# A change to a kernel

A Trainium2 kernel in raw Bass for eight cores. Each change is traced through the code before it is run; then its result is given, and at the end why.

## The inputs

From the reference program:

~~~python
kernel_name = 'mk_xattn_seq_d4_seqx_r8_9e0278'
~~~

The reference program's inputs, by name, type and shape, before any split over the cores:

~~~text
x: float32 [4, 512, 128]
ctx_1024: float32 [4, 154, 128]
L0_xattn_w_qkv: float32 [128, 384]
L0_xattn_b_qkv: float32 [384]
L0_xattn_w_ckv: float32 [128, 256]
L0_xattn_b_ckv: float32 [256]
L0_xattn_g1: float32 [128]
L0_xattn_be1: float32 [128]
L0_xattn_g2: float32 [128]
L0_xattn_be2: float32 [128]
L0_xattn_gf: float32 [128]
L0_xattn_bf: float32 [128]
L0_xattn_w1: float32 [128, 512]
L0_xattn_b1: float32 [512]
L0_xattn_w2: float32 [512, 128]
L0_xattn_b2: float32 [128]
L1_xattn_Wq1: float32 [128, 128]
L1_xattn_Wkv1: float32 [128, 256]
L1_xattn_Wo1: float32 [128, 128]
L1_xattn_bo1: float32 [128]
L1_xattn_Wq2: float32 [128, 128]
L1_xattn_Wkv2: float32 [128, 256]
L1_xattn_Wo2: float32 [128, 128]
L1_xattn_bo2: float32 [128]
L1_xattn_Wff1: float32 [128, 1024]
L1_xattn_bff1: float32 [1024]
L1_xattn_Wff2: float32 [512, 128]
L1_xattn_bff2: float32 [128]
L1_xattn_ln1_s: float32 [128]
L1_xattn_ln1_b: float32 [128]
L1_xattn_ln2_s: float32 [128]
L1_xattn_ln2_b: float32 [128]
L1_xattn_ln3_s: float32 [128]
L1_xattn_ln3_b: float32 [128]
L2_xattn_wq_m: float32 [128, 128]
L2_xattn_bq_m: float32 [128]
L2_xattn_wk_m: float32 [128, 128]
L2_xattn_bk_m: float32 [128]
L2_xattn_wv_m: float32 [128, 128]
L2_xattn_bv_m: float32 [128]
L2_xattn_g_m: float32 [128]
L2_xattn_b_m: float32 [128]
L2_xattn_wq_c: float32 [128, 128]
L2_xattn_bq_c: float32 [128]
L2_xattn_wk_c: float32 [128, 128]
L2_xattn_bk_c: float32 [128]
L2_xattn_wv_c: float32 [128, 128]
L2_xattn_bv_c: float32 [128]
L2_xattn_g_c: float32 [128]
L2_xattn_b_c: float32 [128]
L2_xattn_f0_w: float32 [128, 128]
L2_xattn_f0_b: float32 [128]
L2_xattn_f1_w: float32 [128, 128]
L2_xattn_f1_b: float32 [128]
L2_xattn_g_d: float32 [128]
L2_xattn_b_d: float32 [128]
L3_xattn_Wq: float32 [128, 128]
L3_xattn_Wk: float32 [128, 128]
L3_xattn_Wv: float32 [128, 128]
~~~

## The kernel

This version passes the check below. Parts that the changes do not touch are left out, as marked.

~~~python
from contextlib import ExitStack
import concourse.bass as bass
from concourse import mybir
F32 = mybir.dt.float32
BF16 = mybir.dt.bfloat16
ALU = mybir.AluOpType
ACT = mybir.ActivationFunctionType
AX = mybir.AxisListType
CORES = 8
P = 128
B, T, D = 4, 512, 128
SHARE = CORES // B
HALVES = 2
HT = T // HALVES
TPH = HT // P
NT = T // P
OT = T // SHARE // P
S = 154
SB = S - P
KB = 32
H, DH = 16, 8
PAIRS = H // 2
GROUPS = H // 4
TERMS = 6
KR = TERMS * DH
TILE_ROWS = 64
NEG = 2
HR = NEG + KR
STACK = TILE_ROWS + HR
ONES = 1.0019378662109375
FC = 4
EPS = 1e-5
MASKED = -1.0e30
CAUSAL, SELF, CROSS = 0, 1, 2
HEAD_SCALE = {CAUSAL: float(DH) ** -0.5, SELF: 0.125, CROSS: 0.125}
ROUNDS = 3 * HALVES * GROUPS
Q_RUNS = ((0, 3, 0, True), (3, 2, 1, True), (5, 1, 2, True))
K_RUNS = ((5, 1, 0, False), (3, 2, 0, False), (0, 3, 0, False))
BOUNCED = 16 * len(Q_RUNS)
# ... lines 40 to 45 stand in the diff
    ("L0_xattn_b_qkv", 3), ("L0_xattn_g1", 1), ("L0_xattn_be1", 1), ("L0_xattn_b_ckv", 2),
    ("L0_xattn_gf", 1), ("L0_xattn_bf", 1), ("L0_xattn_b1", 4),
    ("L1_xattn_ln1_s", 1), ("L1_xattn_ln1_b", 1), ("L1_xattn_ln2_s", 1), ("L1_xattn_ln2_b", 1),
# ... lines 49 to 52 left out
ALL_ROWS = sum(n for _, n in COLUMNS)
# ... lines 54 to 77 left out
def round_of(c):
    return c // (HALVES * GROUPS), c // GROUPS % HALVES, c % GROUPS
def key_tiles(c):
    a, hf, _ = round_of(c)
# ... lines 82 to 85 left out
    a, hf, _ = round_of(c)
# ... lines 87 to 98 left out
    a, hf, _ = round_of(c)
# ... lines 100 to 102 left out
def diagonal(c, kt):
    a, hf, _ = round_of(c)
    return a == CAUSAL and kt not in ("A", "B") and kt >= TPH * hf
# ... lines 106 to 111 left out
TABLE_STAY = 3.0
TABLE_OF = {"ST": "exp", "gate": "exp", "hid": "gelu"}
# ... lines 114 to 132 stand in the diff
PE_LATENCY = 0.15
DMA_TIME = 2.8
def plan():
    jobs = {}
    def mm(n, count=1, fp32=True):
        return ("PE", count * (0.005 + n / (592 if fp32 else 2390)))
    def act(n, count=1, columns=0):
        return ("ACT", count * (0.14 + 0.095 * columns + n / 1215))
    def dve(n, count=1):
        return ("DVE", count * (0.1 + n / 960))
    def dve_sb(n, count=1):
        return ("DVE", count * (0.19 + n / 960))
    def pool(n, count=1):
        return ("POOL", count * (0.15 + n / 500))
    def add(job, bank, stages, deps, lag=0.0):
        merged = []
        for engine, cost in stages:
            if merged and merged[-1][0] == engine:
                cost += merged.pop()[1]
            merged.append((engine, cost))
        jobs[job] = (bank, merged, [d for d in deps if d], lag)
    def norm(k, t, src, affine=True):
        add(("stats", k, t), None, [("DVE", 0.74), ("POOL", 0.56 + SEM_HOP)], [src])
        add(("hat", k, t), None, [dve_sb(P, 2 if affine else 1), ("DVE", SEM_HOP)], [("stats", k, t)])
        return ("hat", k, t)
    def tiles_of(hf):
        return range(TPH * hf, TPH * hf + TPH)
    def split(key, n, extra):
# ... lines 161 to 167 stand in the diff
            return None
        add(("mid", *key), None, [dve_sb(n, 2), ("DVE", SEM_HOP), ("SP", 1.5)], [key], 2.2)
        add(("stk", *key), None, [("SP", 0.9)],
            [("mid", *key), ("qzero", HALVES * key[1] + key[2]) if key[0] == "q" else
             ("ones", *key)], 3.2)
        return ("stk", *key)
    for name, there in (("rows", 3.0), ("x0", 3.1), ("x1", 5.8), ("w0", 6.0), ("ctx", 7.0), ("w1", 7.5), ("mask", 8.0),
                        ("bc0", 8.5)):
# ... lines 176 to 188 stand in the diff
            if hf:
                jobs[("stats", 0, t)][2].append(("hat", 0, TPH - 1))
                jobs[n][2].append(("sel", "k", CAUSAL, 0, 0))
            add(("turn", 0, t), "R", [mm(P, 0.55), act(P, 1, 2)], [n, ("col",)])
        turned = [("turn", 0, t) for t in tiles_of(hf)]
        for what in "qk":
# ... lines 195 to 203 left out
    for hf in range(HALVES):
        outs = [[("out", GROUPS * (HALVES * a + hf) + g) for g in range(GROUPS)] for a in range(3)]
        for t in tiles_of(hf):
            add(("att", t), None, [dve(P)], outs[CAUSAL])
            norm(1, t, ("att", t))
# ... lines 209 to 215 stand in the diff
            add(("turn", 3, t), "R", [mm(P, 0.55), act(P, 1, 2)], [("hat", 3, t)])
        turned = [("turn", 3, t) for t in tiles_of(hf)]
        split(("k", SELF, hf), HT, turned)
# ... lines 219 to 227 left out
        for t in tiles_of(hf):
            add(("turn", 12, t), "R", [mm(P, 0.55), act(P)], outs[CROSS])
            add(("wo", CROSS, t), "R", [mm(D), dve(P)], [("turn", 12, t), ("bias", "bo2", t)])
# ... lines 231 to 238 stand in the diff
            add(("kd", t), "R", [mm(P), act(P)], [("turn", 7, t)])
            add(("vd", t), "R", [mm(P), dve(P)], [("turn", 7, t), ("kd", t)])
# ... lines 241 to 257 left out
            add(("pv", a, t), "R", [mm(D, 4 if a == "m" else 2), dve_sb(P), ("DVE", 0.1 + SEM_HOP)], [("pt", a, t)])
# ... lines 259 to 275 left out
    for c in range(ROUNDS):
        a, hf, g = round_of(c)
# ... lines 278 to 295 left out
        add(("nm", c), "R", ([dve(8)] if joined(c) else []) + [("POOL", 0.67 + 2 * SEM_HOP), ("PE", 0.17), act(2 * HT, 2)], units)
        before = ("ST", c - 1, key_tiles(c - 1)[-1]) if c else None
        pv = ("acc", c - 1) if c else None
# ... lines 299 to 309 stand in the diff
        add(("acc", c), None, [act(HT)], [pv, ("out", c - 2) if c >= 2 else None])
        add(("out", c), "R", [mm(P, 1.05), ("DVE", 0.25 + SEM_HOP)], [("acc", c)])
    followers = {j: [] for j in jobs}
    for j, (_, _, deps, _) in jobs.items():
        for d in deps:
            followers[d].append(j)
    rank = {}
    def way(j):
        if (j, 0) not in rank:
            _, stages, _, lag = jobs[j]
            rest = lag + max((way(f) for f in followers[j]), default=0.0)
            for i in reversed(range(len(stages))):
                rest += stages[i][1] + SEM_HOP
                rank[(j, i)] = rest
# ... lines 324 to 330 stand in the diff
    order = {e: [] for e in ENGINES}
    fillers = {}
    for job in jobs:
# ... lines 334 to 336 left out
    waiting = {j: len(set(d)) for j, (_, _, d, _) in jobs.items()}
    ready = {(j, 0): 0.0 for j in jobs if not waiting[j]}
    tiled, table = False, "exp"
    while ready:
        options = []
        for (j, i), at in ready.items():
# ... lines 343 to 349 left out
        first = min(options, key=lambda o: o[0])
        _, e, j, i, unit = max((o for o in options if o[1] == first[1] and o[0] <= first[0] + SLACK),
                               key=lambda o: rank[(o[2], o[3])] - 4 * (o[0] - first[0])
                               - STAY * (o[1] == "PE" and small_tiles(o[2]) != tiled)
                               - TABLE_STAY * (o[1] == "ACT" and TABLE_OF.get(o[2][0], table) != table))
# ... lines 355 to 388 left out
def four_cross_attention_blocks(nc: bass.Bass, out: bass.AP, x_in, ctx_in, mask_in, rows_in, bc_in, weights_in):
    ORDER, BANK_OF, _, _, FILLERS = plan()
    nth = {}
    for engine in ENGINES:
        seen = {}
        for job in ORDER[engine]:
            seen[job[0]] = seen.get(job[0], 0) + 1
            nth[(engine, job)] = seen[job[0]]
    with ExitStack() as ctx:
        def sb(name, shape, dt=F32):
            return ctx.enter_context(nc.sbuf_tensor(name, shape, dt))
        def sem(name):
            return ctx.enter_context(nc.semaphore(name))
        x = sb("x", [P, NT, D])
# ... lines 403 to 419 stand in the diff
        q_stack = sb("q_stack", [P, 3 * HALVES, H, HT], BF16)
        k_stack = sb("k_stack", [P, 2, PAIRS, T], BF16)
        kc_stack = sb("kc_stack", [P, 2, PAIRS, S], BF16)
# ... lines 423 to 428 left out
        raw = sb("raw", [P, 12, HT])
        parts = sb("parts", [P, 12, 3, HT], BF16)
# ... lines 431 to 433 left out
        nm = sb("nm", [P, ROUNDS, TPH, 4, NEG], BF16)
# ... lines 435 to 455 left out
        ident32 = sb("ident32", [P, KB], BF16)
        lin_s = late[:, 1].rearrange("p (n m t) -> p n m t", n=2, m=FC)
# ... lines 458 to 468 left out
        c0, at_col = 0, {}
# ... lines 470 to 473 left out
        def colv(name, i=0):
            return col[:, at_col[name] + i:at_col[name] + i + 1]
# ... lines 476 to 484 left out
        def tile_cols(t):
            return slice(P * t, P * t + P)
        def tiles_of(hf):
            return range(TPH * hf, TPH * hf + TPH)
# ... lines 489 to 494 stand in the diff
            return slice(HT * hf, HT * hf + HT)
        filled = {u: sem("bank_filled_" + u) for u in BANKS}
# ... lines 497 to 499 left out
        mask_loaded = sem("mask_loaded")
        rows_loaded = sem("rows_loaded")
        bc_loaded = [sem(f"bc_loaded{i}") for i in range(len(BROADCAST_SETS) - 1)]
# ... lines 503 to 508 stand in the diff
        q_bias_ready = sem("q_bias_ready")
        head_cols = sem("head_cols")
        picks_set = sem("picks_set")
# ... lines 512 to 518 stand in the diff
        op_no = {key: i for i, key in enumerate(OPERANDS)}
        lead_ready = [sem(f"lead_ready{i}") for i in range(len(OPERANDS))]
        mid_ready = [sem(f"mid_ready{i}") for i in range(len(OPERANDS))]
# ... lines 522 to 525 left out
        nm_step = sem("nm_step")
# ... lines 527 to 538 left out
        tanh_ready = sem("tanh_ready")
        gated = sem("gated")
# ... lines 541 to 549 left out
        turn = {}
        for job in ORDER["PE"]:
# ... lines 552 to 554 left out
        def claim(pe, key):
            u, n = turn[key]
            if n > 1:
                pe.wait_ge(freed[u], n - 1)
            return bank(u)
        def await_bank(eng, key):
            u, n = turn[key]
            eng.wait_ge(filled[u], n)
            return bank(u)
        def fills(key):
            return filled[turn[key][0]]
        def frees(key):
            return freed[turn[key][0]]
        def await_taken(eng, key):
            u, n = turn[key]
            eng.wait_ge(freed[u], n)
# ... lines 571 to 584 left out
        for i, (c, kt) in enumerate(STEPS):
            reads[i] = sum(k != key_tiles(r)[-1] for r, k in STEPS[0:i + 1])
        def slot(c, kt):
            return E[:, step_no[(c, kt)] % SLOTS]
# ... lines 589 to 614 left out
        def pe_turn(pe, job):
# ... lines 616 to 623 left out
            src = xo if k in (8, 9, 10) else x if k == 7 else tm
# ... lines 625 to 671 left out
        def pe_scores_for_max(pe, job):
# ... lines 673 to 685 left out
            kc = kc_stack[0:STACK, min(a, 1), h // 2, :]
# ... lines 687 to 703 left out
            mm.then_inc(fills(job), 1)
        def pe_turn_max(pe, job):
            c = job[1]
            pe.wait_ge(nm_ready, nth[("POOL", job)])
# ... lines 708 to 715 left out
            mm.then_inc(fills(job), 1)
        def pe_shifted_scores(pe, job):
            _, c, kt = job
            a, hf, g = round_of(c)
            l = min(a, 1)
# ... lines 721 to 727 stand in the diff
                if kt == "B":
                    mm = pe.matmul(ps[KB * j:KB * j + KB, 0:HT], kc_stack[0:STACK, l, h // 2, S - KB:S], q,
# ... lines 730 to 738 stand in the diff
            a, hf, g = round_of(c)
            l = min(a, 1)
            e = slot(c, kt)
            first, last = kt == key_tiles(c)[0], kt == key_tiles(c)[-1]
            if first:
                claim(pe, ("acc", c))
                if a != CROSS:
                    for b in range(hf + 1) if a == CAUSAL else range(HALVES):
                        await_taken(pe, ("v", a, b))
# ... lines 748 to 753 stand in the diff
                h = 4 * g + j
                o = ps[KB * j:KB * j + DH + 1, q0:HT]
                if kt == "B":
# ... lines 757 to 764 left out
        def pe_hidden(pe, job):
            what, t = job
# ... lines 767 to 777 stand in the diff
        def pe_ffn_out(pe, job):
            _, l, t = job
            w = pe_weight(pe, "L1_xattn_Wff2" if l else "L0_xattn_w2")
            if l:
                pe.wait_ge(hidden_ready, nth[("DVE", ("gate", t))])
            else:
                await_taken(pe, ("hid", t))
# ... lines 785 to 788 left out
            mm.then_inc(fills(job), 1)
        def pe_token_major(pe, job, src, w):
            pe.matmul(claim(pe, job)[:, 0:D], src, w, start=True, stop=True).then_inc(fills(job), 1)
        def pe_feature_major(pe, job, w, src):
            ps = claim(pe, job)
            pe.matmul(ps[:, 0:src.shape[-1]], w, src, start=True, stop=True).then_inc(fills(job), 1)
# ... lines 795 to 808 left out
        def pe_turn_probs(pe, job):
# ... lines 810 to 815 left out
            mm.then_inc(fills(job), 1)
        def pe_one_head_values(pe, job):
# ... lines 818 to 828 left out
            mm.then_inc(fills(job), 1)
# ... lines 830 to 833 left out
        def pe_job(pe, job):
            what = job[0]
            if job in FILLERS and job in turn:
                pe_keep_busy(pe, job)
# ... lines 838 to 844 stand in the diff
                pe.transpose(ps[:, 0:P], ctx_a[:, :], ident[:, :])
                pe.transpose(ps[:, P:S], ctx_b[:, :], ident[0:SB, 0:SB]).then_inc(fills(job), 1)
# ... lines 847 to 899 left out
                for key in [("turn", 7, i) for i in tiles_of(t)] if a == "m" else [("turn", 8 if a == "c" else 10, t)]:
# ... lines 901 to 906 left out
            elif what == "vx":
# ... lines 908 to 911 left out
                pe.matmul(ps[0:SB, D:2 * D], ctx_t[:, P:S], w, start=True, stop=True).then_inc(fills(job), 1)
# ... lines 913 to 923 left out
            elif what == "h2":
# ... lines 925 to 928 left out
                pe.matmul(ps[:, 0:D], qd[:, own(t)], w, start=True, stop=True).then_inc(fills(job), 1)
# ... lines 930 to 934 left out
        IDN = ACT.Identity
        GAINS = {0: ("L0_xattn_g1", "L0_xattn_be1"), 2: ("L0_xattn_gf", "L0_xattn_bf"),
# ... lines 937 to 943 stand in the diff
                act_fetch(act, TABLE_AFTER[job[0:-1]])
        def act_fetch(act, function):
            o = next(free_columns)
# ... lines 947 to 957 left out
        def act_turn(act, job):
            _, k, t = job
            ps = await_bank(act, job)[:, 0:P]
            if k in GAINS:
                if k == 0:
                    await_taken(act, ("col",))
# ... lines 964 to 977 left out
        def act_job(act, job):
# ... lines 979 to 984 left out
            elif what == "ctxT":
                ps = await_bank(act, job)
                act.copy(ctx_t[:, :], ps[:, 0:S]).then_inc(frees(job), 1)
# ... lines 988 to 995 left out
            elif what == "kc":
                if job[1] == 0:
                    await_taken(act, ("col",))
                act_lead(act, job, 1.0, 0.0 if job[1] else colv("L0_xattn_b_ckv"))
            elif what == "sel":
                key, g = job[1:-1], job[-1]
                ps = await_bank(act, job)[0:STACK]
                act.wait_ge(head_cols, 2)
                if key[0] == "q":
                    for par in range(2):
                        i = act.mul(q_stack[0:STACK, HALVES * key[1] + key[2], 4 * g + par:4 * g + 4:2, :],
                                    ps.rearrange("p (i t) -> p i t", i=2), own_head[0:STACK, par:par + 1])
                else:
# ... lines 1009 to 1014 stand in the diff
                for r in (0, TILE_ROWS):
                    i = act.copy(q_stack[r:r + NEG, HALVES * a + hf, 4 * g + r // TILE_ROWS:4 * g + 4:2, :],
                                 ps.bitcast(BF16)[r:r + NEG, 0:2 * HT].rearrange("p (i t) -> p i t", i=2))
                i.then_inc(frees(job), 1)
            elif what == "ST":
                _, c, kt = job
                ps = await_bank(act, job)
# ... lines 1022 to 1028 left out
                r.then_inc(frees(job), 1)
            elif what == "acc":
                c = job[1]
                ps = await_bank(act, job)
                if c >= 2:
                    await_bank(act, ("out", c - 2))
                act.copy(acc_s[:, c % 2, :], ps[:, 0:HT]).then_inc(frees(job), 1)
                await_taken(act, job)
# ... lines 1037 to 1069 stand in the diff
            elif what == "qd":
                _, a, t = job
                ps = await_bank(act, job)
                if a == "m":
                    act.wait_ge(colx_ready, COLX)
                act.activation(qd[:, own(t)], ps[:, 0:P], IDN,
                               bias=0.0 if a == "d" else colx[:, 1 + "mc".index(a):2 + "mc".index(a)],
                               scale=float(D) ** -0.5 if a == "d" else 0.125).then_inc(frees(job), 1)
            elif what == "kx":
                a = job[1]
                ps = await_bank(act, job)
                act.activation(kx[a][:, :], ps[:, 0:S], IDN,
                               bias=colv("L2_xattn_bk_c") if a == "c" else 0.0).then_inc(frees(job), 1)
            elif what == "Sd":
                _, a, t = job
                act.wait_ge(dmaxed, nth[("DVE", job)])
                ps = await_bank(act, job)
                act.activation(probs[:, t, 0:KEYS[a]], ps[:, 0:KEYS[a]], ACT.Exp,
                               bias=nmx[:, t:t + 1], accum_out=rsum[:, t:t + 1]).then_inc(frees(job), 1)
            elif what == "pt":
                _, a, t = job
                ps = await_bank(act, job).rearrange("p (k n) -> p k n", k=NT)
# ... lines 1092 to 1096 left out
                r.then_inc(frees(job), 1)
            elif what == "h1":
                ps = await_bank(act, job)
                act.activation(qd[:, own(job[1])], ps[:, 0:P], ACT.Gelu, bias=colv("L2_xattn_f0_b"))\
                   .then_inc(frees(job), 1)
            elif what == "h2":
                t = job[1]
                act.wait_ge(h2_biased, nth[("DVE", job)])
# ... lines 1105 to 1111 stand in the diff
            load_broadcasts(act, 0)
            for job in ORDER["ACT"]:
# ... lines 1114 to 1120 left out
        def dve_stats(dve, job):
            _, k, t = job
            src = norm_src(k, t)
            if k == 0:
                dve.wait_ge(x_loaded[t // TPH], 16)
            elif k == 1:
                dve.wait_ge(x_attended, nth[("DVE", ("att", t))])
            elif k in (2, 7, 9):
                await_hat(dve, k - 1, t)
            elif k == 3:
                await_taken(dve, ("ffn", 0, t))
            elif k in (4, 5):
                await_taken(dve, ("wo", SELF if k == 4 else CROSS, t))
            elif k in (6, 8):
                await_taken(dve, ("pv", "m" if k == 6 else "c", t))
# ... lines 1136 to 1144 left out
        def dve_hat(dve, job):
            _, k, t = job
            src = norm_src(k, t)
# ... lines 1148 to 1154 left out
            mid = (tm if k == 1 else t1)[:, t, :]
# ... lines 1156 to 1168 left out
        def dve_unit_max(dve, job):
# ... lines 1170 to 1172 left out
            if what == "ctx":
                w = 1 if joined(c) else 0
                o, src = mx[:, c, w, :, j], ps[:, 0:TPH * S].rearrange("p (t s) -> p t s", s=S)
            elif what == "half":
                o, src = mx[:, c, i, :, j], ps.rearrange("p (t s) -> p t s", s=HT)
            else:
                m = T if a == SELF else (TPH * hf + i + 1) * P + (S if what == "both" else 0)
                o, src = mx[:, c, 0, i, j:j + 1], ps[:, 0:m]
            dve.tensor_reduce(o, src, AX.X, ALU.max).then_inc(frees(job), 1)
        def dve_values(dve, job):
# ... lines 1183 to 1185 left out
            if a == CAUSAL:
                dve.wait_ge(bc_loaded[0], 16)
                bias = bcv("L0_xattn_b_qkv").rearrange("p (h d) -> p h d", d=DH).unsqueeze(1)
# ... lines 1189 to 1192 left out
        def dve_context_values(dve, job):
# ... lines 1194 to 1196 left out
            bias = bcv("L0_xattn_b_ckv")
            o, src = vc_a[:, l, :, 0:DH], ps[:, 0:D].rearrange("p (h d) -> p h d", d=DH)
# ... lines 1199 to 1202 left out
            src = ps[:, D:2 * D].rearrange("p (g j d) -> p g j d", g=GROUPS, d=DH)
# ... lines 1204 to 1219 left out
        def dve_job(dve, job):
            what = job[0]
            if what == "v_ones":
# ... lines 1223 to 1229 left out
                for buf in (v_self, vc_a, vc_b):
                    dve.memset(buf[:], 1.0).then_inc(v_ones, 1)
                dve.wait_ge(v_ones, 3)
            elif what == "sels":
                dve.memset(picks[:], 0.0).then_inc(picks_begun, 1)
                dve.wait_ge(consts, 5)
                with nc.allow_low_precision("one of the four terms is 1, the others are 0"):
                    dve.tensor_reduce(ident32[:, :], identb.rearrange("p (b m) -> p m b", m=KB), AX.X, ALU.max)\
                       .then_inc(picks_begun, 1)
                dve.wait_ge(picks_begun, 2)
                src = ident32.rearrange("p (i par r) -> p i par r", i=2, r=DH)
                for side, slots in enumerate((Q_SLOTS, K_SLOTS)):
                    rows_of = picks[:, side].rearrange("p k i (par m) -> p k i par m", par=2)
                    for term in range(3):
                        for k in slots[term]:
                            i = dve.tensor_copy(rows_of[:, term, :, :, NEG + k:NEG + k + KR - TERMS + 1:TERMS], src)
                i.then_inc(picks_set, 1)
# ... lines 1247 to 1252 stand in the diff
                dve_hat(dve, job)
            elif what == "v":
                dve_values(dve, job)
            elif what in ("q", "k", "kc"):
# ... lines 1257 to 1260 left out
                bias = {("k", CAUSAL): ("L0_xattn_b_qkv", 1), ("kc", 0): ("L0_xattn_b_ckv", 0)}.get(job[0:2])
# ... lines 1262 to 1267 left out
                else:
                    i = dve.tensor_tensor(rest, rest if what == "q" else ps, lead, ALU.subtract)
                i.then_inc(frees(job), 1)
# ... lines 1271 to 1278 stand in the diff
            elif what == "sel":
                key, g = job[1:-1], job[-1]
                n = S if key[0] == "kc" else HT
                ps = await_bank(dve, job)[0:STACK, 0:2 * n].rearrange("p (i t) -> p i t", i=2)
# ... lines 1283 to 1285 left out
                dve.tensor_scalar(o, ps, neg_rows[0:STACK, :], None, ALU.add).then_inc(frees(job), 1)
# ... lines 1287 to 1294 left out
            elif what == "out":
# ... lines 1296 to 1298 left out
                ps = await_bank(dve, job)[:, 0:HT].rearrange("p (t j e) -> p t j e", t=TPH, e=KB)
# ... lines 1300 to 1302 left out
                dve.tensor_tensor(o, ps[:, :, :, 0:DH],
                                  rden[:, n % 2].unsqueeze(3).to_broadcast([P, TPH, 4, DH]), ALU.mult)\
                   .then_inc(frees(job), 1)
            elif what == "att":
                t = job[1]
                for g in range(GROUPS):
                    await_taken(dve, ("out", GROUPS * (t // TPH) + g))
# ... lines 1310 to 1312 left out
            elif what == "wo":
                dve_residual(dve, job, "bo1" if job[1] == SELF else "bo2", job[2])
            elif what == "gate":
# ... lines 1316 to 1328 stand in the diff
            elif what == "vd":
                ps = await_bank(dve, job)[:, 0:D]
                dve.tensor_tensor(vd[:, job[1], :], ps, bcv("L2_xattn_bv_m"), ALU.add).then_inc(frees(job), 1)
            elif what == "own":
                dve.tensor_copy(xo[:, job[1], :], await_bank(dve, job)[:, 0:D]).then_inc(frees(job), 1)
            elif what == "vx":
                a = job[1]
                ps = await_bank(dve, job)
# ... lines 1337 to 1342 left out
                r.then_inc(frees(job), 1)
            elif what == "Sd":
                _, a, t = job
                ps = await_bank(dve, job)
                dve.tensor_reduce(nmx[:, t:t + 1], ps[:, 0:KEYS[a]], AX.X, ALU.max, negate=True).then_inc(dmaxed, 1)
            elif what == "pv":
# ... lines 1349 to 1351 left out
                dve.wait_ge(rinv_ready, nth[("DVE", job)])
# ... lines 1353 to 1367 left out
        def pool_bias(pool, job):
# ... lines 1369 to 1376 left out
            else:
                await_taken(pool, {"bo1": ("ffn", 0, t), "bo2": ("wo", SELF, t), "bff2": ("wo", CROSS, t)}[key])
            o, src = (xob, xo) if key in "mc" else (xb, x)
            pool.tensor_tensor(o[:, t, :], src[:, t, :], bcv(BIASES[key]), ALU.add).then_inc(x_biased, 1)
        def pool_job(pool, job):
            what = job[0]
            if what == "ones":
                if nth[("POOL", job)] == 1:
                    await_taken(pool, ("sel", "kc", 0, 0))
                if job[1] == "k":
                    buf = k_stack[0:TILE_ROWS + NEG, job[2], :, cols(job[3])]
                else:
                    buf = kc_stack[0:TILE_ROWS + NEG, job[2]]
                pool.memset(buf.bitcast(F32), ONES).then_inc(ones_rows, 1)
            elif what == "qzero":
                if nth[("POOL", job)] == 1:
                    await_taken(pool, ("sel", "kc", 0, 0))
                pool.memset(q_stack[0:STACK, job[1]].rearrange("p a t -> p (a t)").bitcast(F32), 0.0)\
# ... lines 1395 to 1405 stand in the diff
                pool.tensor_tensor(rs[:, t:t + 1], ve[:, t:t + 1], nhalf[:, 0:1], ALU.pow).then_inc(rstd_ready, 1)
            elif what == "bias":
                pool_bias(pool, job)
            elif what == "nm":
                c = job[1]
                n = nth[("POOL", job)]
                if joined(c):
                    pool.wait_ge(max_joined, nth[("DVE", job)])
# ... lines 1414 to 1416 left out
                pool.tensor_scalar(hi, m, -1.0, None, ALU.mult).then_inc(nm_step, 1)
# ... lines 1418 to 1420 left out
                pool.tensor_scalar(lo, r, -1.0, None, ALU.mult).then_inc(nm_ready, 1)
        @block.gpsimd
        def _(pool):
            pool.memset(ident[:, :], 0.0).then_inc(consts, 1)
            pool.memset(identb[:, :], 0.0).then_inc(consts, 1)
# ... lines 1426 to 1446 left out
        def sp_job(sp, job):
            what = job[0]
# ... lines 1449 to 1454 stand in the diff
            elif what == "mid":
                key = job[1:]
# ... lines 1457 to 1459 left out
                for slot0, n, part, same in Q_RUNS if key[0] == "q" else K_RUNS:
                    sp.wait_ge((lead_ready, mid_ready, parts_ready)[part if same else n - 1][o], 1)
                    src = parts[:, o, part:part + (1 if same else n), 0:m]
                    sp.dma_start(dram[:, slot0:slot0 + n, :], src.to_broadcast([P, n, m]) if same else src)\
                      .then_inc(bounced[o], 16)
            elif what == "stk":
# ... lines 1466 to 1468 left out
                if key[0] == "q":
                    sp.wait_ge(q_zeroed, nth[("POOL", ("qzero", HALVES * key[1] + key[2]))])
                else:
                    sp.wait_ge(ones_rows, nth[("POOL", ("ones", *key))])
                sp.wait_ge(bounced[o], BOUNCED)
                src = dram.rearrange("(pr par r) k t -> par (r k) pr t", par=2, r=DH)
                for par in range(2):
                    sp.dma_start(stack(par), src[par]).then_inc(stacked[o], 16)
# ... lines 1477 to 1499 left out
def kernel(**inputs):
# ... lines 1501 to 1504 left out
    rows = np.concatenate([a[name][0:n * P].reshape(n, P) for name, n in COLUMNS])
# ... lines 1506 to 1511 left out
    for core in range(CORES):
        b, s = divmod(core, SHARE)
        token = np.arange(T) ^ s
        mask = np.where(token[None, 0:P] <= token[0:P, None], np.float32(0), np.float32(MASKED))
# ... lines 1516 to 1520 left out
    for core in range(CORES):
# ... lines 1522 to 1524 left out
~~~

## The check

Each version is built for the chip and then run in the instruction-level simulator with its race detector on. The run must end, and the outputs must be finite and agree with the reference within bounds. A version can fail by a data race, a semaphore race, a deadlock, NaN or inf, wrong values, a read of memory that it has not written, or a refusal by the build. The simulator fills memory that was never written with NaN and refuses most reads of bytes that still belong to an earlier tile.

## Change 1, to the kernel above

~~~diff
--- before.py
+++ after.py
@@ -40,6 +40,7 @@
 STACKED = 16 * 2
 SLOTS = 6
 PICKED = (("q", 0, 0), ("k", 0, 0), ("kc", 0), ("k", 1, 1), ("q", 2, 1))
+CAST_BY_ACT = (("q", 0, 0), ("k", 0, 0), ("kc", 0))
 Q_SLOTS = ((0, 1, 2), (3, 4), (5,))
 K_SLOTS = ((0, 3, 5), (1, 4), (2,))
 COLUMNS = [
@@ -114,19 +115,13 @@
 STAY = 2.0
 def small_tiles(job):
     return job[0] in ("PV", "nm", "vc", "sel") or job[0] == "ST" and job[2] == "B"
-def first_half_chain(job):
+AHEAD = {
+}
+def group_of(job):
     what = job[0]
-    if what in ("acc", "out"):
-        return round_of(job[1])[1] == 0
-    if what in ("mid", "stk"):
-        job = job[1:]
-    if what == "sel":
-        return False
-    if job[0] in ("q", "k", "v"):
-        return job[2] == 0 and job[1] in (SELF, CROSS)
-    return (what in ("att", "hid", "ffn", "wo", "gate", "lin") or what == "bias" and job[1] not in ("m", "c")
-            or what in ("stats", "hat", "turn") and job[1] in (1, 2, 3, 4, 5, 7, 11, 12)) and job[-1] < TPH
-FIRST_HALF_AHEAD = 4.0
+    if what in ("S", "nm", "ST", "PV", "acc", "out"):
+        return (what, *round_of(job[1])[0:2])
+    return job[0:4] if what in ("sel", "mid", "stk") else job
 ROTATING = ("R0", "R1", "R2")
 PAIRED = ("A", "B")
 SEM_HOP = 0.07
@@ -161,7 +156,7 @@
         add(key, "ACC" if key == ("q", CAUSAL, 0) else "R",
             [mm(n), act(n, 2 if key[:2] == ("q", CAUSAL) else 1), dve(n)], extra)
         if key in PICKED:
-            add(("mid", *key), None, [dve_sb(n, 2), ("DVE", SEM_HOP)], [key])
+            add(("mid", *key), None, ([act(n)] if key in CAST_BY_ACT else [dve_sb(n)]) + [dve_sb(n), ("DVE", SEM_HOP)], [key])
             for g in range(GROUPS):
                 copy = [act(2 * HT, 2)] if key[0] == "q" else [act(2 * n)] if key == ("k", SELF, 1) else [dve(2 * n)]
                 add(("sel", *key, g), "R", [mm(n, 6, False)] + copy, [("mid", *key), ("sels",)])
@@ -176,13 +171,15 @@
         add(("load", name), None, [("LOAD_" + name, there)], [])
     add(("later",), None, [("SP", 1.4)], [("mid", "k", CAUSAL, 0), ("mid", "kc", 0)], 16.0)
     add(("mask",), None, [dve(P)], [("load", "mask")])
+    add(("kept",), "R", [mm(P, 0.55), dve(P)], [("load", "mask"), ("nm", 0)])
     add(("v_ones",), None, [("DVE", 1.8)], [("hat", 0, TPH - 1)])
     add(("sels",), None, [("DVE", 2.0)], [])
     for key, time, after in ((("k", CAUSAL, 1), 0.9, ("sel", "kc", 0, 0)), (("k", SELF, 0), 0.9, ("nm", 0)), (("kc", 1), 0.6, ("nm", 0))):
         add(("ones", *key), None, [("POOL", time)], [after])
     for i in range(1, 3 * HALVES - 1):
         add(("qzero", i), None, [("POOL", 1.8)], [("nm", i - 1) if i > 1 else ("sel", "kc", 0, 0)])
-    add(("col",), "R", [mm(P, 1, False), act(36), act(1), pool(4, 4)], [("load", "rows")])
+    add(("col",), "R", [mm(P, 1, False), act(36), act(1), pool(1, 2)], [("load", "rows")])
+    add(("split",), None, [pool(P, 6), ("POOL", 5 * SEM_HOP)], [("nm", 0), ("later",)])
     for hf in range(HALVES):
         for t in tiles_of(hf):
             n = norm(0, t, ("load", f"x{hf}"), False)
@@ -209,7 +206,7 @@
             norm(2, t, ("hat", 1, t), False)
             add(("bias", "b2", t), None, [pool(P)], [("hat", 2, t)])
             add(("turn", 2, t), "R", [mm(P, 0.55), act(P, 1, 2)], [("hat", 2, t)])
-            add(("hid", t), "R", [mm(P, 4), act(P, 4, 1)], [("turn", 2, t)])
+            add(("hid", t), "R", [mm(FC * P, 1, False), mm(P, 4), act(FC * P)], [("turn", 2, t), ("split",)])
             add(("ffn", 0, t), "R", [mm(D, 4), dve(P)], [("hid", t), ("bias", "b2", t)])
             add(("bias", "bo1", t), None, [pool(P)], [("ffn", 0, t)])
             norm(3, t, ("ffn", 0, t), False)
@@ -231,8 +228,8 @@
             add(("bias", "bff2", t), None, [pool(P)], [("wo", CROSS, t)])
             norm(5, t, ("wo", CROSS, t), False)
             add(("turn", 5, t), "R", [mm(P, 0.55), act(P, 1, 2)], [("hat", 5, t)])
-            add(("lin", t), "R", [mm(P, 4), act(P, 4, 1)], [("turn", 5, t)])
-            add(("gate", t), "AB", [mm(P, 4), act(P, 2, 1), act(P, 2, 1), dve(P, 4), dve_sb(FC * P), ("DVE", SEM_HOP)],
+            add(("lin", t), "R", [mm(FC * P, 1, False), mm(P, 4), act(FC * P)], [("turn", 5, t)])
+            add(("gate", t), "AB", [mm(2 * P, 2, False), mm(P, 4), act(2 * P, 2), dve(2 * P, 2), dve_sb(FC * P), ("DVE", SEM_HOP)],
                 [("turn", 5, t), ("lin", t)])
             add(("ffn", 1, t), "R", [mm(D, 4), dve(P)], [("gate", t), ("bias", "bff2", t)])
             add(("turn", 7, t), "R", [mm(P, 0.55), act(P)], [("ffn", 1, t)])
@@ -299,11 +296,13 @@
         for i, kt in enumerate(key_tiles(c)):
             n = HT - first_query(c, kt)
             columns = n if kt == "B" else 4 * n
-            add(("ST", c, kt), "AB", [mm(n + P * diagonal(c, kt), 1 if kt == "B" else 4, False), act(columns)], [("nm", c), before,
+            add(("ST", c, kt), "AB", [mm(n, 1 if kt == "B" else 4, False), act(columns)], [("nm", c), before,
                 ("PV", *steps[steps.index((c, kt)) - SLOTS]) if steps.index((c, kt)) >= SLOTS else None])
             before = ("ST", c, kt)
+            if diagonal(c, kt):
+                add(("cut", c, kt), None, [dve_sb(4 * P)], [before, ("kept",)])
             add(("PV", c, kt), "ACC" if i == 0 else None, [("PE", 0.01 + n / 592)],
-                [before, pv] + ([("v", a, hf), ("v", a, 0)] if a == CAUSAL else
+                [("cut", c, kt) if diagonal(c, kt) else before, pv] + ([("v", a, hf), ("v", a, 0)] if a == CAUSAL else
                                 [("v", a, 0), ("v", a, 1)] if a == SELF else [])
                 + ([("vc", min(a, 1))] if a != SELF else []))
             pv = ("PV", c, kt)
@@ -324,7 +323,7 @@
         return rank[(j, 0)]
     for j in jobs:
         way(j)
-    rank = {(j, i): r + FIRST_HALF_AHEAD * first_half_chain(j) for (j, i), r in rank.items()}
+    rank = {(j, i): r + AHEAD.get(group_of(j), 0.0) for (j, i), r in rank.items()}
     clock = {e: 0.0 for e in ENGINES}
     free = {u: 0.0 for u in ROTATING + PAIRED + ("ACC",)}
     done, banks, busy = {}, {}, {e: 0.0 for e in ENGINES}
@@ -403,17 +402,20 @@
         tm = sb("tm", [P, NT, D])
         xb = sb("xb", [P, NT, D])
         fm = sb("fm", [P, T])
-        rows = sb("rows", [ALL_ROWS, P])
+        rows = sb("rows", [3 * KB, P])
+        row_rest = sb("row_rest", [3 * KB, P])
+        row_terms = sb("row_terms", [3 * KB, P], BF16)
         col = sb("col", [P, ALL_ROWS])
-        colx = sb("colx", [P, 3 + 2 * FC])
+        colx = sb("colx", [P, 3])
         bc = sb("bc", [P, len(BROADCASTS), D])
         wsets = [sb(f"wset{i}", [P, n]) for i, n in enumerate(SET_COLUMNS)]
         ident = sb("ident", [P, P])
         identb = sb("identb", [P, P], BF16)
         maskf = sb("maskf", [P, P])
         maskb = sb("maskb", [P, P], BF16)
+        kept = sb("kept", [P, P])
         nhalf = sb("nhalf", [P, TPH])
-        unused = sb("unused", [P, 6])
+        unused = sb("unused", [P, 12])
         ctx_a = sb("ctx_a", [P, D])
         ctx_b = sb("ctx_b", [SB, D])
         ctx_t = sb("ctx_t", [P, S])
@@ -489,6 +491,10 @@
         def gate_cols(ps, m):
             o = (m // (FC // 2)) * 512 + m % (FC // 2) * P
             return ps[:, o:o + P]
+        def gate_bank(ps, i):
+            return ps[:, 512 * i:512 * i + FC // 2 * P].rearrange("p (m t) -> p m t", t=P)
+        def gate_half_of(buf, i):
+            return buf[:, FC // 2 * i:FC // 2 * (i + 1), :]
         def hidden(t):
             return hid0[:, t // TPH, :, tile_cols(t % TPH)]
         def cols(hf):
@@ -503,6 +509,7 @@
         w_loaded = [sem(f"w_loaded{i}") for i in range(len(WEIGHT_SETS))]
         consts = sem("consts")
         mask_ready = sem("mask_ready")
+        cut_done = sem("cut_done")
         ones_rows = sem("ones_rows")
         q_zeroed = sem("q_zeroed")
         picks_begun = sem("picks_begun")
@@ -512,7 +519,9 @@
         v_ones = sem("v_ones")
         vc_cleared = sem("vc_cleared")
         colx_ready = sem("colx_ready")
-        COLX = 4
+        COLX = 2
+        rows_again = sem("rows_again")
+        rows_split = sem("rows_split")
         OPERANDS = ([("k", a, h) for a in (CAUSAL, SELF) for h in range(HALVES)]
                     + [("q", a, h) for a in (CAUSAL, SELF, CROSS) for h in range(HALVES)]
                     + [("kc", l) for l in range(2)])
@@ -721,7 +730,6 @@
             await_taken(pe, ("nm", c))
             ps = claim(pe, job)
             q0 = first_query(c, kt)
-            masked = diagonal(c, kt)
             for j in range(4):
                 h = 4 * g + j
                 q = q_stack[0:STACK, HALVES * a + hf, h, q0:HT]
@@ -730,9 +738,7 @@
                                    start=True, stop=True, tile_position=(0, KB * j), skip_group_check=True)
                     continue
                 k = kc_stack[0:STACK, l, h // 2, 0:P] if kt == "A" else k_stack[0:STACK, a, h // 2, kt * P:(kt + 1) * P]
-                mm = pe.matmul(ps[:, j * HT:j * HT + HT - q0], k, q, start=True, stop=not masked)
-                if masked:
-                    mm = pe.matmul(ps[:, j * HT:j * HT + P], maskb[:, :], identb[:, :], start=False, stop=True)
+                mm = pe.matmul(ps[:, j * HT:j * HT + HT - q0], k, q, start=True, stop=True)
             mm.then_inc(fills(job), 1)
         def pe_weighted_values(pe, job):
             _, c, kt = job
@@ -748,6 +754,8 @@
                 if a != SELF:
                     pe.wait_ge(vc_cleared, 4 * nth[("DVE", ("vc", l))])
             await_taken(pe, ("ST", c, kt))
+            if diagonal(c, kt):
+                pe.wait_ge(cut_done, nth[("DVE", ("cut", c, kt))])
             ps = bank("ACC")
             q0 = first_query(c, kt)
             for j in range(4):
@@ -767,11 +775,21 @@
             name, k, first = {"hid": ("L0_xattn_w1", 2, 0), "gate": ("L1_xattn_Wff1", 5, FC),
                               "lin": ("L1_xattn_Wff1", 5, 0)}[what]
             w = pe_weight(pe, name)
+            pe.wait_ge(picks_begun, 2)
+            pe.wait_ge(rows_split, 6)
+            ps = claim(pe, job)
+            bias = at_col["L0_xattn_b1" if what == "hid" else "L1_xattn_bff1"] + first
+            n = FC // 2 if what == "gate" else FC
+            for m in range(0, FC, n):
+                o = 512 * (m // n)
+                which = ident32[0:3 * KB, bias + m:bias + m + n].unsqueeze(2).to_broadcast([3 * KB, n, P])
+                pe.matmul(ps[:, o:o + n * P].rearrange("p (m t) -> p m t", m=n), row_terms[:, :], which,
+                          start=True, stop=False)
             await_taken(pe, ("turn", k, t))
-            ps = claim(pe, job)
             for m in range(FC):
                 mm = pe.matmul(gate_cols(ps, m) if what == "gate" else ps[:, m * P:(m + 1) * P],
-                               w[:, (first + m) * P:(first + m + 1) * P], fm[:, tile_cols(t)], start=True, stop=True)
+                               w[:, (first + m) * P:(first + m + 1) * P], fm[:, tile_cols(t)],
+                               start=False, stop=(m % n == n - 1))
                 if what == "gate" and m == FC // 2 - 1:
                     mm.then_inc(gate_half, 1)
             mm.then_inc(fills(job), 1)
@@ -838,7 +856,11 @@
             if what == "col":
                 pe.wait_ge(rows_loaded, 16)
                 ps = claim(pe, job)
-                pe.transpose(ps[:, 0:ALL_ROWS], rows[:, :], ident[0:ALL_ROWS, 0:ALL_ROWS]).then_inc(fills(job), 1)
+                pe.transpose(ps[:, 0:ALL_ROWS], rows[0:ALL_ROWS, :], ident[0:ALL_ROWS, 0:ALL_ROWS]).then_inc(fills(job), 1)
+            elif what == "kept":
+                pe.wait_ge(mask_loaded, 16)
+                ps = claim(pe, job)
+                pe.transpose(ps[:, 0:P], maskf[:, :], ident[:, :]).then_inc(fills(job), 1)
             elif what == "ctxT":
                 pe.wait_ge(ctx_loaded, 32)
                 ps = claim(pe, job)
@@ -937,7 +959,7 @@
                  3: ("L1_xattn_ln1_s", "L1_xattn_ln1_b"), 4: ("L1_xattn_ln2_s", "L1_xattn_ln2_b"),
                  5: ("L1_xattn_ln3_s", "L1_xattn_ln3_b")}
         TABLE_AFTER = {("pt", "c"): ACT.Gelu, ("h2",): ACT.Exp}
-        free_columns = iter(range(6))
+        free_columns = iter(range(12))
         def act_fetch_for_next(act, job):
             if job[0:-1] in TABLE_AFTER and all(ORDER["ACT"].index(job) >= ORDER["ACT"].index((*job[0:-1], t))
                                                 for t in range(OT)):
@@ -1009,6 +1031,11 @@
                     i = act.activation(k_stack[0:STACK, key[1], 2 * g:2 * g + 2, cols(key[2])],
                                        ps.rearrange("p (i t) -> p i t", i=2), IDN, bias=neg_rows[0:STACK, :])
                 i.then_inc(frees(job), 1)
+            elif what == "mid":
+                o = op_no[job[1:]]
+                m = S if job[1] == "kc" else HT
+                await_taken(act, job[1:])
+                act.copy(parts[:, o, 1, 0:m], raw[:, o, 0:m]).then_inc(mid_ready[o], 1)
             elif what == "nm":
                 ps = await_bank(act, job)
                 a, hf, g = round_of(job[1])
@@ -1037,33 +1064,26 @@
                 act.sem_inc(acc_copied, 1)
             elif what == "hid":
                 t = job[1]
-                ps = await_bank(act, job)
-                for m in range(FC):
-                    r = act.activation(hidden(t)[:, m, :], ps[:, m * P:(m + 1) * P], ACT.Gelu,
-                                       bias=colv("L0_xattn_b1", m))
-                r.then_inc(frees(job), 1)
+                ps = await_bank(act, job).rearrange("p (m t) -> p m t", m=FC)
+                act.activation(hidden(t), ps, ACT.Gelu).then_inc(frees(job), 1)
                 if table_to_fetch(job) == ACT.Exp:
                     act_fetch(act, ACT.Exp)
             elif what == "lin":
                 t = job[1]
-                act.wait_ge(colx_ready, COLX)
                 of_slot = [j[1] for j in ORDER["ACT"] if j[0] == "lin" and j[1] % 2 == t % 2]
                 if of_slot.index(t) > 0:
                     act.wait_ge(hidden_ready, nth[("DVE", ("gate", of_slot[of_slot.index(t) - 1]))])
-                ps = await_bank(act, job)
-                for m in range(FC):
-                    i = act.activation(lin_s[:, t % 2, m, :], ps[:, m * P:(m + 1) * P], IDN,
-                                       bias=colx[:, 3 + FC + m:4 + FC + m], scale=0.5)
-                i.then_inc(frees(job), 1)
+                ps = await_bank(act, job).rearrange("p (m t) -> p m t", m=FC)
+                act.mul(lin_s[:, t % 2], ps, 0.5).then_inc(frees(job), 1)
             elif what == "gate":
                 t = job[1]
                 act.wait_ge(gate_half, nth[("PE", job)])
                 ps = bank(turn[job][0])
-                for m in range(FC):
-                    if m == FC // 2:
+                for i in range(2):
+                    if i:
                         await_bank(act, job)
-                    act.activation(hidden(t)[:, m, :], gate_cols(ps, m), ACT.Tanh,
-                                   bias=colx[:, 3 + m:4 + m], scale=0.851).then_inc(tanh_ready, 1)
+                    act.activation(gate_half_of(hidden(t), i), gate_bank(ps, i), ACT.Tanh, scale=0.851)\
+                       .then_inc(tanh_ready, 1)
             elif what == "kd":
                 ps = await_bank(act, job)
                 act.activation(kd[:, tile_cols(job[1])], ps[:, 0:P], IDN, bias=colv("L2_xattn_bk_m")).then_inc(frees(job), 1)
@@ -1105,7 +1125,7 @@
                 act.activation(to[:, t, :], to[:, t, :], ACT.Gelu).then_inc(h2_ready, 1)
         @block.scalar
         def _(act):
-            act.dma_start(rows[:, :], rows_in).then_inc(rows_loaded, 16)
+            act.dma_start(rows[0:ALL_ROWS, :], rows_in).then_inc(rows_loaded, 16)
             load_weights(act, 0)
             load_weights(act, 1)
             act.dma_start(maskf[:, :], mask_in).then_inc(mask_loaded, 16)
@@ -1247,6 +1267,15 @@
             elif what == "mask":
                 dve.wait_ge(mask_loaded, 16)
                 dve.tensor_copy(maskb[:, :], maskf[:, :]).then_inc(mask_ready, 1)
+            elif what == "kept":
+                ps = await_bank(dve, job)
+                dve.tensor_scalar(kept[:, :], ps[:, 0:P], 0.0, 3.0e38, ALU.is_equal, ALU.mult).then_inc(frees(job), 1)
+            elif what == "cut":
+                _, c, kt = job
+                await_taken(dve, ("kept",))
+                await_taken(dve, ("ST", c, kt))
+                e = slot(c, kt)[:, :, 0:P]
+                dve.tensor_tensor(e, e, kept[:, :].unsqueeze(1).to_broadcast([P, 4, P]), ALU.min).then_inc(cut_done, 1)
             elif what == "stats":
                 dve_stats(dve, job)
             elif what == "hat":
@@ -1271,8 +1300,9 @@
             elif what == "mid":
                 o = op_no[job[1:]]
                 m = S if job[1] == "kc" else HT
-                await_taken(dve, job[1:])
-                dve.tensor_copy(parts[:, o, 1, 0:m], raw[:, o, 0:m]).then_inc(mid_ready[o], 1)
+                if job[1:] not in CAST_BY_ACT:
+                    await_taken(dve, job[1:])
+                    dve.tensor_copy(parts[:, o, 1, 0:m], raw[:, o, 0:m]).then_inc(mid_ready[o], 1)
                 dve.wait_ge(mid_ready[o], 1)
                 dve.tensor_tensor(parts[:, o, 2, 0:m], raw[:, o, 0:m], parts[:, o, 1, 0:m], ALU.subtract)\
                     .then_inc(parts_ready[o], 1)
@@ -1316,13 +1346,11 @@
                 t, n = job[1], nth[("DVE", job)]
                 await_taken(dve, ("lin", t))
                 ps = bank(turn[job][0])
-                for m in range(FC):
-                    if m % (FC // 2) == 0:
-                        dve.wait_ge(tanh_ready, FC * (nth[("ACT", job)] - 1) + m + FC // 2)
-                    dve.scalar_tensor_tensor(out=lin_s[:, t % 2, m, :], in0=gate_cols(ps, m),
-                                             scalar=colv("L1_xattn_bff1", FC + m), in1=lin_s[:, t % 2, m, :],
-                                             op0=ALU.add, op1=ALU.mult).then_inc(gated, 1)
-                dve.wait_ge(gated, FC * n)
+                for i in range(2):
+                    dve.wait_ge(tanh_ready, 2 * (nth[("ACT", job)] - 1) + i + 1)
+                    lin = gate_half_of(lin_s[:, t % 2], i)
+                    dve.tensor_tensor(lin, gate_bank(ps, i), lin, ALU.mult).then_inc(gated, 1)
+                dve.wait_ge(gated, 2 * n)
                 dve.sem_inc(freed[turn[job][0]], 1)
                 dve.scalar_tensor_tensor(out=hidden(t), in0=hidden(t), scalar=1.0, in1=lin_s[:, t % 2],
                                          op0=ALU.add, op1=ALU.mult).then_inc(hidden_ready, 1)
@@ -1395,11 +1423,24 @@
                     .then_inc(q_zeroed, 1)
             elif what == "col":
                 await_taken(pool, job)
-                b1 = at_col["L1_xattn_bff1"] + FC
-                for o, src, m, f in ((1, colv("L2_xattn_bq_m"), 1, 0.125),
-                                     (2, colv("L2_xattn_bq_c"), 1, 0.125), (3, col[:, b1:b1 + FC], FC, 0.851),
-                                     (3 + FC, col[:, b1 - FC:b1], FC, 0.5)):
-                    pool.tensor_scalar(colx[:, o:o + m], src, f, None, ALU.mult).then_inc(colx_ready, 1)
+                for o, src in ((1, colv("L2_xattn_bq_m")), (2, colv("L2_xattn_bq_c"))):
+                    pool.tensor_scalar(colx[:, o:o + 1], src, 0.125, None, ALU.mult).then_inc(colx_ready, 1)
+            elif what == "split":
+                pool.wait_ge(rows_loaded, 16)
+                pool.wait_ge(rows_again, 32)
+                pool.tensor_scalar(row_terms[:, :], rows[:, :], 1.0, None, ALU.mult).then_inc(rows_split, 1)
+                pool.wait_ge(rows_split, 1)
+                pool.tensor_tensor(row_rest[:, :], rows[:, :], row_terms[:, :], ALU.subtract).then_inc(rows_split, 1)
+                pool.wait_ge(rows_split, 2)
+                second, third = slice(KB, 2 * KB), slice(2 * KB, 3 * KB)
+                pool.tensor_scalar(row_terms[second, :], row_rest[second, :], 1.0, None, ALU.mult).then_inc(rows_split, 1)
+                pool.tensor_scalar(row_terms[third, :], row_rest[third, :], 1.0, None, ALU.mult).then_inc(rows_split, 1)
+                pool.wait_ge(rows_split, 4)
+                pool.tensor_tensor(row_rest[third, :], row_rest[third, :], row_terms[third, :], ALU.subtract)\
+                    .then_inc(rows_split, 1)
+                pool.wait_ge(rows_split, 5)
+                pool.tensor_scalar(row_terms[third, :], row_rest[third, :], 1.0, None, ALU.mult).then_inc(rows_split, 1)
+                pool.wait_ge(rows_split, 6)
             elif what == "stats":
                 t = job[2]
                 pool.wait_ge(var_eps, nth[("DVE", job)])
@@ -1449,6 +1490,8 @@
             if what == "later":
                 for there in (w_loaded[0], w_loaded[1], mask_loaded, bc_loaded[0]):
                     sp.wait_ge(there, 16)
+                for i in (1, 2):
+                    sp.dma_start(rows[KB * i:KB * i + ALL_ROWS, :], rows_in).then_inc(rows_again, 16)
                 load_weights(sp, 2)
                 load_broadcasts(sp, 1)
                 load_weights(sp, 3)
~~~

### Trace

1. The hunks in diff order.
- `CAST_BY_ACT` names three operands.
- `AHEAD` and `group_of` replace the first-half priority, so the job order moves.
- `mid` gains an ACT stage.
- New plan jobs: `kept` (bank R), `cut` and `split`. The costs of `col`, `hid`, `lin` and `gate` change, and PV depends on `cut`.
- Buffers: `rows` [96,128], `row_rest`, `row_terms` bf16, `colx` [P,3], `kept`, `unused` [P,12].
- Helpers `gate_bank` and `gate_half_of`. Semaphores `cut_done`, `rows_again`, `rows_split`. COLX goes from 4 to 2.
- PE: no mask matmul in ST, a `cut_done` wait in PV, bias matmuls opening hid/gate/lin, a `kept` transpose, and the `col` source sliced.
- ACT: `mid`; hid, lin and gate batched without bias.
- DVE: `kept`, `cut`, half of `mid`, and gate in two steps.
- Pool: `col` shortened, `split` added. SP: two more loads of `rows_in`.

2. Operand casts. ACT runs `await_taken(act, job[1:])`, copies `raw[:, o]` to `parts[:, o, 1]` and increments `mid_ready[o]`. Could DVE now subtract before its own write of `raw` has landed, since its `await_taken` is skipped? The DVE residual instruction increments `frees(job)`, ACT waits for that count, and DVE then does `dve.wait_ge(mid_ready[o], 1)`. The chain is DVE write, ACT copy, DVE subtract. `mid_ready[o]` receives exactly one increment on either path, because `if job[1:] not in CAST_BY_ACT` removes the other.

3. Row copies. `act.dma_start(rows[0:ALL_ROWS, :])` fills the first group, and SP writes `rows[32:32+ALL_ROWS]` and `rows[64:64+ALL_ROWS]`. Is ALL_ROWS 32? The printed entries give 3+1+1+2+1+1+4 = 13, then 4, so 17. The names used elsewhere are ln3_s, ln3_b, bff1 (8 columns, since gate reads FC+m), bq_m, bq_c, bk_m, bk_c and f0_b. These add 15, which makes 32. The list itself is partly left out, but every used name is counted. With 32 the three groups tile 0..95 exactly: nothing is unwritten, and PE's `col` read of 0..31 is disjoint from SP's writes.

4. `split`. Pool waits 16 on `rows_loaded` and 32 on `rows_again`; two DMAs of 16 make 32, the full sum. `row_terms` = bf16(rows), count 1. `row_rest` = rows − terms, count 2. Rows 32..63 and 64..95 of `row_terms` take bf16(rest), counts 3 and 4. Rows 64..95 of `row_rest` subtract that term, count 5, and are rounded into `row_terms`, count 6. Each dependent step waits for the whole preceding count, so waiting for 4 needs both of the independent writes. The three groups hold high, middle and low terms. All operands are SBUF, legal for Pool, with starts at 0, 32 and 64.

5. Bias matmul. `ident32` has KB = 32 columns and is 1 where p mod 32 equals the column, so for column b the contraction over 96 rows gives high+mid+low of row b at output partition p. For hid n = 4: one matmul, m = 0, o = 0, 512 columns, one bank. For gate n = 2: m = 0 gives o = 0 and m = 2 gives o = 512, 256 columns in each bank. The gate index is bff1 + FC + m and lin's is bff1 + m, matching `first`. The largest is below 32. Both operands are bf16.

6. Accumulation. Can the fp32 matmuls with `start=False` lose the bias? The Trainium skill (PSUM page) says a first matmul clears its bank's bits and sets those of the columns written, and later ones add where set. Hid covers all 512 columns first; gate opens each bank separately. No later `start=True` touches those banks within the group. Stops fall at m = 3 for hid, and at m = 1 and 3 for gate, each the last write in its bank. The stop covers a narrower range than the start, but the removed mask matmul likewise stopped P columns of a wider start.

7. The moved claim. `claim` now precedes `await_taken(pe, ("turn", k, t))`. If both use one bank, `claim` already waits for the turn's release. `fm` is still read only after that wait. `rows_split` reaches 6 from Pool, and the plan puts `split` before `hid`; lin and gate follow hid through ffn, norm 3 and so on. `picks_begun` 2 comes from `sels`, and `ident32` has no later printed write. No cycle appears.

8. Gate sequence. PE signals `gate_half` at m = 1, when bank 0 is complete. ACT reads bank 0 while PE writes bank 1; the bank-1 bias is already issued before bank 0's weight matmuls. ACT waits for filled before bank 1. DVE step i waits 2(n−1)+i+1: for the first gate 1 and 2, for the third 5 and 6, for the fourth 7 and 8. Thus DVE takes bank 0 while ACT takes bank 1, never the same one. DVE then waits `gated` 2n before releasing the pair and reading `lin`. Tanh(0.851(g+b)) plus 1, times 0.5(l+b') and (g+b), matches the old algebra. Each multiply has one PSUM input.

9. `colx`. The Pool job increments twice and COLX is 2; the `lin` wait that went guarded only `colx`, which lin no longer reads. `qd` reads columns 1 and 2, both still written.

10. Mask. Formerly `matmul(maskb, identb)` gave mask[query, key] at [key, query]; transposing `maskf` gives the same orientation. `is_equal` 0 times 3e38 gives 3e38 where kept and 0 where masked (−1e30). `min` with a non-negative exponential keeps it or yields 0. Can an unmasked future score overflow? An fp32 exp needs a shifted score near 88, unlikely at these scales.

11. Cut position. The old mask sat at `ps[:, j*HT:j*HT+P]`, the first P columns after `q0`. For kt = TPH*hf the start is column 0; for the next tile `q0` is presumably 128. The new slice is `slot(c, kt)[:, :, 0:P]`, right only if ACT stores compactly. The ACT write and the PV read of `e` are left out, so this stays open.

12. Cut ordering. DVE waits for the ST bank's release, which ACT gives after writing E; PE waits for `cut_done` at the DVE order of `("cut", c, kt)`. Slot reuse waits on PV, which is now behind the cut. `kept` is waited through its own bank release count. Both inputs are SBUF from partition 0.

13. Order and space. `AHEAD` is empty and the first-half priority is gone, so the topological order moves. Exp/gelu fetches are at most about four each way for hid plus two, within 12 columns. SBUF grows by roughly 1.3 KiB; the total cannot be formed. Three more semaphores are small against the 256 on the core, of which some are reserved.

14. Weighing. No certain fault is found. The riskiest new access is the DVE in-place `min` on an E slot that ACT writes and PE reads, closed by `await_taken(dve, ("ST", c, kt))` and `pe.wait_ge(cut_done, ...)`. The remaining doubt is E's unseen column layout, the left-out rows list, and space. The forecast is a pass.

Verdict before the run: it passes the check (chance of passing: 80 in 100).

### Result

The version passed the check.

## Why change 1 passed

A near version failed with a data race:

~~~text
RaceCondition: Serialization hazard (Pool instruction with Q7 core 0 reading SBUF partitions 64-79 then Pool instruction with Q7 core 4 reading SBUF partitions 64-79): the earlier instruction is Pool instruction #33 and engine Pool is only synchronized with Pool instructions through #32 when the current instruction issues; two Q7 cores both reading, or both writing, the same 16 SBUF partitions at the same time can corrupt data and hang the Pool engine (seen on trn2 hardware). Make the Pool engine wait for the earlier instruction's completion before it issues the current one.
Earlier instruction:
[cut]
~~~

From that version to this one:

~~~diff
--- before.py
+++ after.py
@@ -790,5 +790,5 @@
                 mm = pe.matmul(gate_cols(ps, m) if what == "gate" else ps[:, m * P:(m + 1) * P],
                                w[:, (first + m) * P:(first + m + 1) * P], fm[:, tile_cols(t)],
-                               start=False, stop=True)
+                               start=False, stop=(m % n == n - 1))
                 if what == "gate" and m == FC // 2 - 1:
                     mm.then_inc(gate_half, 1)
@@ -1441,4 +1441,5 @@
                 pool.wait_ge(rows_split, 5)
                 pool.tensor_scalar(row_terms[third, :], row_rest[third, :], 1.0, None, ALU.mult).then_inc(rows_split, 1)
+                pool.wait_ge(rows_split, 6)
             elif what == "stats":
                 t = job[2]
~~~

The fragile place is the end of Pool's `split` job. The rule comes from the message: two Q7 cores may not both read, or both write, the same 16 SBUF partitions at once. Cores count from the operand's start partition. The last `tensor_scalar` works on `third`, partitions 64 to 95, so core 0 reads 64-79. A following Pool instruction that starts at partition 0 has core 4 on 64-79. Issue order does not separate them, and the Trainium skill (GPSIMD Engine Reference) likewise says that consecutive Pool instructions are no barrier between cores. The closing `pool.wait_ge(rows_split, 6)` holds Pool until all six increments have come, the last operation's among them.

The near version lacks that wait. Its message gives core 0 then core 4 on 64-79, synchronized only through #32 when #33 is the earlier instruction. The only Pool line that the repair adds is the wait for that operation's increment, and the race is gone with it. That makes #33 the last `tensor_scalar`, behind `pool.wait_ge(rows_split, 5)`; the follower is not named. The other differing line, the `stop` of the PE matmuls, orders no Pool instruction.

Inside the job, waits for 1, 2, 4 and 5 separate the overlapping steps. The unwaited `second` and `third` casts touch 32-63 and 64-95, which are disjoint.

PE's waits for 6 do not protect this, because they hold PE and not Pool's next instruction. The simulator pass shows no chip behaviour; a chip run was not run.

The trace in hindsight. The forecast was right, but the pass was not reached through the risk that the near version exposes. Step 4 counted the six increments and the data waits correctly. It never mapped the operations starting at 32 and 64 to Q7 cores, nor looked at the Pool instruction after the job, so it did not name the final wait. Step 14's false words are "The riskiest new access is the DVE in-place `min`"; the riskier one is the last Pool read from partition 64. Step 13's "roughly 1.3 KiB" is a little high: 512 + 256 + 512 − 32 + 24 = 1272 bytes per partition before any padding, 1.24 KiB. Steps 3, 11 and 13 leaned on left-out lines for the row total, E's layout and the table fetches and space. The pass settles those for the simulator and the build only.

To carry over. When a change adds Pool instructions on a partition slice starting above 0, map their Q7 cores from that start, and check for a Pool wait for the earlier instruction's completion, or an explicit drain, between each one and any other Pool instruction, the next job's first instruction included, in which a different core also reads, or also writes, the same 16 partitions.
